# A change to a kernel

A Trainium2 kernel in raw Bass. Each change is traced through the code before it is run; then its result is given, and at the end why.

## The inputs

From the reference program:

~~~python
kernel_name = 'mk_xattn_seq_d2_seqx_r4_8c29da'
~~~

The reference program's inputs, by name, type and shape:

~~~text
x: float32 [2, 512, 320]
ctx_768: float32 [2, 1024, 192]
L0_xattn_w_q: float32 [320, 320]
L0_xattn_w_k: float32 [192, 320]
L0_xattn_w_v: float32 [192, 320]
L0_xattn_w_k_dis: float32 [192, 320]
L0_xattn_w_v_dis: float32 [192, 320]
L0_xattn_w_out: float32 [320, 320]
L0_xattn_b_out: float32 [320]
L1_xattn_Wq: float32 [320, 320]
L1_xattn_Wk: float32 [192, 320]
L1_xattn_Wv: float32 [192, 320]
L1_xattn_Wo: float32 [320, 320]
L1_xattn_bo: float32 [320]
~~~

## The kernel

This version passes the check below. Parts that the changes do not touch are left out, as marked.

~~~python
import concourse.bass as bass
import numpy as np
from concourse import mybir
from contextlib import ExitStack
ALU = mybir.AluOpType
ACT = mybir.ActivationFunctionType
AX = mybir.AxisListType
F32 = mybir.dt.float32
BF16 = mybir.dt.bfloat16
F32R = mybir.dt.float32r
def two_layer_cross_attention(nc, x, ctx_768, w_q0, w_k0, w_v0, w_kd0, w_vd0, w_out0, b_out0,
                              w_q1, w_k1, w_v1, w_o1, b_o1, out):
    B, SQ, DM = x.shape
    SK, DC = ctx_768.shape[1:]
    P = 128
    NT = B * SQ // P
    TB = NT // B
    NKT = SK // P
    H0, D0, NS, TOK = 8, 40, 3, 16
    SETS = (0, SK - TOK, TOK)
    KEY0 = NS * TOK
    COL0 = H0 * KEY0
    H1, D1, GH = 20, 16, 4
    GW = GH * D1
    GB = H1 // GH
    NG = B * GB
    CH = [(0, 128), (128, 128), (256, 64)]
    CC = [(0, 128), (128, 64)]
    HC = [(0, 3), (3, 3), (6, 2)]
    NPAIR = [(0, 0), (0, 1), (1, 0)]
    STK = len(NPAIR) * D1
# ... lines 32 to 38 stand in the diff
    NM = NG * UNITS
    STEPS = NG * NKT
# ... lines 41 to 70 stand in the diff
        last_in[bank] = u
    def ring():
        for n in range(35):
            yield n % 5
        n = 0
# ... lines 76 to 78 left out
    def place_all():
        m_ring = ring()
        fixed = {"tok": 3, "pT": 3, "x1": 4}
        x_at = 0
        for u in EARLY:
            if u[0] in ("w", "e0", "i0"):
                continue
            elif u[0] == "m":
                placed(u, next(m_ring))
            elif u[0] == "s":
                placed(u, 3 + u[1] % 3)
            elif u[0] == "s0":
                placed(u, u[1] % 3)
            elif u[0] in fixed:
                placed(u, fixed[u[0]])
            elif u[0] == "xT" and u[1] == 0:
                placed(u, u[2])
            else:
                placed(u, 5 + x_at % 3)
                x_at += 1
        for t in range(STEPS):
            for h in range(GH):
                n, m = LEAD + 4 * t + h, GH * (t + 1) + h
                if h == 3 and t in X_AT:
                    placed(X_AT[t], 7)
                if n < NM:
                    placed(("m", n), next(m_ring))
                if m < GH * STEPS:
# ... lines 107 to 115 stand in the diff
            placed(("fin", t), 2 + t % 2)
    place_all()
    order = [u for u in bank_of if u[0] in "kqv"]
    proj_no = {u: f for f, u in enumerate(order)}
    split_no = {u: k for k, u in enumerate(u for u in order if u[0] != "v")}
    k_parts = nc.dram_tensor("k_parts", [2, B * DM, SK], F32, kind="Internal").ap()
    q_parts = nc.dram_tensor("q_parts", [2, B * DM, SQ], F32, kind="Internal").ap()
    with ExitStack() as ctx:
        def sb(name, shape, dt=F32):
            return ctx.enter_context(nc.sbuf_tensor(name, shape, dt))
# ... lines 126 to 130 left out
        ident_f = sb("ident_f", [P, P])
        xs = sb("xs", [P, NT, DM])
        cs0, wq0, _, wk1, wv1, wout0 = passing(("cs0", [P, NKT, DC]), ("wq0", [P, 3, DM]), ("V_first_end", [P, 64]),
                                               ("wk1", [P, 2, DM]), ("wv1", [P, 2, DM]), ("wout0", [P, 3, DM]))
        V = sb("V", [P, NG, NKT, GW])
        wk0, wkd0, wv0, _, wvd0, wq1, mask_k, mask_v, _, x0Tl0 = passing(
# ... lines 137 to 139 left out
        KS = sb("KS", [P, BUF, PAIRS, SK], F32R)
        q0T0, x0T0 = passing(("q0T0", [P, 3, SQ]), ("x0T0", [P, 3, SQ]))
        QS = sb("QS", [P, BUF, PAIRS, SQ], F32R)
        cT0, cTl0 = passing(("cT0", [P, 2, SK]), ("cTl0", [P, 1, SK]))
        probs = sb("probs", [P, 2 * GH, SQ])
        xT0, xTl0 = passing(("xT0", [P, 3, SQ]), ("xTl0", [P, 2, SQ]))
        attn = sb("attn", [P, TB, NG, GW])
        VS = sb("VS", [P, 2, NKT, GH, 2 * D1])
        v0bd, tok, tokT, kvs = passing(("v0bd", [P, 3, B, COL0]), ("tok", [KEY0, B, DC]), ("tokT", [P, 2, B, NS, TOK]), ("kvs", [P, 2, DM]))
        cT1, cTl1 = passing(("cT1", [P, 2, SK]), ("cTl1", [P, 1, SK]))
        wo1h = sb("wo1h", [P, 3, DM])
        wo1l = sb("wo1l", [P, 3, DM])
        oT = sb("oT", [P, 2, 3, P])
        oTl = sb("oTl", [P, 2, 2, P])
        sb("rest_of_layer_one", [P, 320])
        x0T1, x0Tl1 = passing(("x0T1", [P, 3, SQ]), ("x0Tl1", [P, 2, SQ]))
        xT1 = sb("xT1", [P, 3, SQ])
        xTl1 = sb("xTl1", [P, 2, SQ])
        (wo1,) = passing(("wo1", [P, 3, DM]))
        wq0h = sb("wq0h", [P, 3, DM])
        wq0l = sb("wq0l", [P, 3, DM])
        wk1h, wk1l, wv1h, wv1l = (sb(name, [P, 2, DM]) for name in ("wk1h", "wk1l", "wv1h", "wv1l"))
        wq1h, wq1l = (sb(name, [P, 3, DM]) for name in ("wq1h", "wq1l"))
        q0T1 = sb("q0T1", [P, 3, SQ])
        cs1 = sb("cs1", [P, NKT, DC])
# ... lines 165 to 171 stand in the diff
        parts = sb("parts", [P, PB, 2, 512])
        o_raw = sb("o_raw", [P, SQ])
        o_turned = sb("o_turned", [P, SQ])
        bias0 = sb("bias0", [P, DM])
        bias1 = sb("bias1", [P, DM])
        o_rec = sb("o_rec", [P, TB * GH])
        mx = sb("mx", [P, BUF, UNITS])
        neg = sb("neg", [P, PAIRS, TB, 2])
        neg_p = sb("neg_p", [P, 2, 2, PAIRS, TB])
        mT = sb("mT", [2 * GH, SQ])
        ps = ctx.enter_context(nc.psum_tensor("ps", [P, 8, 512], F32))
        x0T, x0Tl, xT, xTl = (x0T0, x0T1), (x0Tl0, x0Tl1), (xT0, xT1), (xTl0, xTl1)
        q0T, cs, cT, cTl = (q0T0, q0T1), (cs0, cs1), (cT0, cT1), (cTl0, cTl1)
# ... lines 185 to 194 left out
        kv0_mm, kv_copied, kvT_mm, k0bd_made, v0bd_made = sem("kv0_mm"), sem("kv_copied"), sem("kvT_mm"), sem("k0bd_made"), sem("v0bd_made")
        u_mm, u_copied = sem("u_mm"), sem("u_copied")
        s0_mm, max0_done, sub0_done = sem("s0_mm"), sem("max0_done"), sem("sub0_done")
        exp0_done, sum0_done, rec0_done, norm0_done = sem("exp0_done"), sem("sum0_done"), sem("rec0_done"), sem("norm0_done")
        pT_mm, pT_copied = sem("pT_mm"), sem("pT_copied")
        xb_done, x1_mm, x1_added = sem("xb_done"), sem("x1_mm"), sem("x1_added")
        x1T_mm, x1T_copied, x1T_low, x1b_done = sem("x1T_mm"), sem("x1T_copied"), sem("x1T_low"), sem("x1b_done")
        w_high, w_low = sem("w_high"), sem("w_low")
# ... lines 203 to 205 left out
        stack_in = [sem(f"stack_in{j}") for j in range(BUF)]
# ... lines 207 to 214 left out
        split_weights = [(wq0, wq0h, wq0l, 2, wq0_in), (wk1, wk1h, wk1l, 1, wk1_in), (wq1, wq1h, wq1l, 2, wq1_in),
                         (wv1, wv1h, wv1l, 1, wv1_in), (wo1, wo1h, wo1l, 2, wo1_in)]
        WQ0, WK1, WQ1, WV1, WO1 = range(5)
        def products(w_cols, wh, wl, x_cols, xh, xl):
            whole = wh.shape[1] - 1
            pairs = []
            for k in range(whole):
                pairs += [(wh[:, k, w_cols], xh[:, k, x_cols]), (wh[:, k, w_cols], xl[:, k, x_cols]), (wl[:, k, w_cols], xh[:, k, x_cols])]
            pairs += [(wh[:, whole, w_cols], xh[:, whole, x_cols]), (wl[:, whole, w_cols], xh[:, whole, x_cols])]
            return [(a.bitcast(F32R), b.bitcast(F32R)) for a, b in pairs]
        def outputs_over_sums(g, o):
            dst = attn[:, :, g, :].rearrange("p q (h d) -> p q h d", d=D1)
            o = o.rearrange("p (m c) -> p m c", c=2 * D1)[:, :, 0:D1].rearrange("p (q h) d -> p q h d", q=TB)
            return dst, o, o_rec[:, :].rearrange("p (q h) -> p q h", q=TB).unsqueeze(3).to_broadcast([P, TB, GH, D1])
        def load_weight(eng, dst, w, rows, s):
            whole, rest = w.shape[0] // rows, w.shape[0] % rows
            eng.dma_start(dst[0:rows, 0:whole, :], w[0:whole * rows, :].rearrange("(c p) n -> p c n", p=rows)).then_inc(s, 16)
            eng.dma_start(dst[0:rest, whole, :], w[whole * rows:, :]).then_inc(s, 16)
        def local(t):
            return slice(t % TB * P, (t % TB + 1) * P)
# ... lines 235 to 237 left out
        def _(sp):
            xv = x.rearrange("b (t p) n -> b p t n", p=P)
            cv = ctx_768.rearrange("b (t p) n -> b p t n", p=P)
            sp.dma_start(xs[:, 0:TB, :], xv[0]).then_inc(x_in[0], 16)
# ... lines 242 to 245 left out
            load_weight(sp, wout0, w_out0, HC[0][1] * D0, wout0_in)
# ... lines 247 to 249 left out
            sp.dma_start(xs[:, TB:NT, :], xv[1]).then_inc(x_in[1], 16)
            sp.dma_start(cs1[:, :, :], cv[1]).then_inc(c_in[1], 16)
            def store(u):
                k = split_no[u]
                r0, n = CH[u[2]]
                rows = slice(u[1] * DM + r0, u[1] * DM + r0 + n)
                dst = q_parts[:, rows, :] if u[0] == "q" else k_parts[:, rows, u[3] * 512:u[3] * 512 + 512]
                sp.wait_ge(lo_done, k + 1)
                sp.dma_start(dst.rearrange("a r n -> r a n"), parts[0:n, k % PB, :, :]).then_inc(stored[k], 16)
            def load(g, stack, scratch, parts_of):
                for n, a in enumerate(parts_of):
                    for side, (r0, _) in enumerate(SIDES):
                        v = scratch[a, g * GW:(g + 1) * GW, :].rearrange("(p s d) n -> s d p n", s=2, d=D1)[side]
                        sp.dma_start(stack[r0 + n * D1:r0 + n * D1 + D1, g % BUF, :, :].bitcast(F32), v).then_inc(stack_in[g % BUF], 16)
            def load_k(g):
                for half in range(2):
                    sp.wait_ge(stored[split_no[("k", g // GB, g % GB // 2, half)]], 16)
                if g < BUF:
                    sp.wait_ge(ones_ready, g + 1)
                else:
                    sp.wait_ge(s_mm, (g - BUF + 1) * NKT * GH)
                load(g, KS, k_parts, [pk for _, pk in NPAIR])
            def load_q(g):
                sp.wait_ge(stored[split_no[("q", g // GB, g % GB // 2)]], 16)
                if g < BUF:
                    sp.wait_ge(s0_mm, TB)
                else:
                    sp.wait_ge(s_mm, (g - BUF + 1) * NKT * GH)
                load(g, QS, q_parts, [pq for pq, _ in NPAIR])
            def max_rows(g):
                sp.wait_ge(mT_copied, g + 1)
                for side, (r0, _) in enumerate(SIDES):
                    sp.dma_start(QS[r0 + STK:r0 + STK + 2, g % BUF, :, :].bitcast(F32), mT[side * GH:(side + 1) * GH, :]).then_inc(m_in, 16)
            def store_out(t):
                sp.wait_ge(fin_added, t + 1)
                sp.dma_start(out.rearrange("b (t p) n -> (b t) p n", p=P)[t], xs[:, t, :]).then_inc(out_done, 16)
            store(("k", 0, 0, 0))
            store(("k", 0, 0, 1))
# ... lines 288 to 297 stand in the diff
            max_rows(0)
            for t in range(STEPS):
                g, kt = t // NKT, t % NKT
                u = X_AT.get(t - 1, ("",))
                if u[0] in ("k", "q"):
                    store(u)
                elif u[0] == "fin":
                    store_out(u[1])
                if t == NKT:
                    sp.wait_ge(q0_mm, 2 * 3)
# ... lines 308 to 316 stand in the diff
        @block.gpsimd
        def _(pool):
            pool.memset(ident_f[:, :], 0.0).then_inc(id_step, 1)
            pool.memset(mask_k[:, :], 1.0).then_inc(mask_step, 1)
            pool.wait_ge(id_step, 1)
            pool.affine_select(out=ident_f[:, :], in_=ident_f[:, :], compare_op=ALU.not_equal, fill=1.0, base=0,
# ... lines 323 to 326 left out
            pool.affine_select(out=mk, in_=mk, compare_op=ALU.is_ge, fill=0.0, base=0,
                               pattern=[[-D0, 3], [0, KEY0]], channel_multiplier=1).then_inc(mask_step, 1)
            pool.wait_ge(mask_step, 2)
            pool.affine_select(out=mk, in_=mk, compare_op=ALU.is_ge, fill=0.0, base=D0 - 1,
                               pattern=[[D0, 3], [0, KEY0]], channel_multiplier=-1).then_inc(mask_step, 1)
# ... lines 332 to 334 left out
            pool.tensor_scalar(mv[:, :, TOK:2 * TOK], mk[:, :, TOK:2 * TOK], 1.0, None, ALU.mult).then_inc(mask_ready, 1)
            pool.memset(kvs[:, :, :], 0.0).then_inc(zero_ready, 1)
            pool.memset(v0bd[:, :, :, :], 0.0).then_inc(zero_ready, 1)
            def add_bias0(b):
                pool.wait_ge(x_in[b], 16)
                pool.wait_ge(xT_mm, 3 * b + 3)
                pool.wait_ge(bias_in, 32)
                xb = xs[:, b * TB:(b + 1) * TB, :]
# ... lines 343 to 354 stand in the diff
            pool.memset(VS[:, :, :, :, :], 1.0).then_inc(vs_ready, 1)
            normalise0(0)
            pool.wait_ge(kv0_mm, 2)
# ... lines 358 to 373 stand in the diff
                if g >= 2:
                    pool.wait_ge(pv_mm, (g - 1) * NKT)
                src = V[:, g, :, :].rearrange("p k (h d) -> p k h d", h=GH)
                pool.tensor_copy(VS[:, g % 2, :, :, 0:D1], src).then_inc(v_staged, 1)
            def neg_parts(g):
                pool.wait_ge(neg_made, 2 * g + 2)
                high, low = (neg_p[:, :, a, :, :].rearrange("x s p q -> x p q s") for a in range(2))
                pool.tensor_tensor(low, neg[:, :, :, :], high, ALU.subtract).then_inc(neg_done, 1)
# ... lines 382 to 384 left out
                pool.tensor_tensor(*outputs_over_sums(g, o_turned[:, :]), ALU.mult).then_inc(o_norm, 1)
            neg_parts(0)
            pool.wait_ge(vs_ready, 1)
            stage_v(0)
            for t in range(STEPS):
# ... lines 390 to 401 stand in the diff
        def _(act):
            load_weight(act, wq0, w_q0, P, wq0_in)
            for n, t0 in enumerate(SETS):
                act.dma_start(tok[n * TOK:(n + 1) * TOK, :, :], ctx_768[:, t0:t0 + TOK, :].rearrange("b t n -> t b n")).then_inc(tok_in, 16)
            act.dma_start(cs0[:, :, :], ctx_768.rearrange("b (t p) n -> b p t n", p=P)[0]).then_inc(c_in[0], 16)
            load_weight(act, wk1, w_k1, P, wk1_in)
            load_weight(act, wv1, w_v1, P, wv1_in)
            def weight_high(m):
                w, high, low, whole, w_in = split_weights[m]
                n = CH[2][1]
                act.wait_ge(w_in, 32)
                act.copy(high[:, 0:whole, :].bitcast(F32R), w[:, 0:whole, :]).then_inc(w_high, 1)
                act.copy(high[0:n, whole, :].bitcast(F32R), w[0:n, whole, :]).then_inc(w_high, 1)
                act.copy(high[n:2 * n, whole, :].bitcast(F32R), w[0:n, whole, :]).then_inc(w_high, 1)
            def x_high_part(b, c):
                n = CH[c][1]
                act.wait_ge(xT_mm, 3 * b + c + 1)
                act.copy(x0T[b][0:n, c, :].bitcast(F32R), ps[0:n, bank_of["xT", b, c], :]).then_inc(x_high, 1)
            def copy_q0(b, c):
                n = HC[c][1] * D0
                act.wait_ge(q0_mm, 3 * b + c + 1)
                act.copy(q0T[b][0:n, c, :], ps[0:n, bank_of["q0", b, c], :]).then_inc(q0_copied, 1)
            def copy_u(b, k):
                act.wait_ge(u_mm, 3 * b + k + 1)
                act.copy(U[:, b, k, :], ps[:, bank_of["U", b, k], 0:DM]).then_inc(u_copied, 1)
            def context_high(v):
# ... lines 428 to 430 left out
                act.copy(cT[v // 4][0:n, c, key_half(v)].bitcast(F32R), ps[0:n, bank_of["cT", v], :]).then_inc(cT_copied, 1)
            def copy_kv0(kv):
                act.wait_ge(kv0_mm, kv + 1)
                act.wait_ge(zero_ready, 1)
                for b in range(B):
                    rows = slice(b * HALF, b * HALF + KEY0)
# ... lines 437 to 443 stand in the diff
                    act.wait_ge(x1_mm, t - 1)
                act.copy(pT[:, t % 2, :], ps[:, bank_of["pT", t], 0:COL0]).then_inc(pT_copied, 1)
            def x1_high(t):
                act.wait_ge(x1T_mm, t + 1)
                bank = ps[:, bank_of["x1T", t], :]
                act.copy(xT[t // TB][:, 0:2, local(t)].bitcast(F32R), bank[:, 0:2 * P].rearrange("p (c n) -> p c n", c=2)).then_inc(x1T_copied, 1)
                act.copy(xT[t // TB][0:64, 2, local(t)].bitcast(F32R), bank[0:64, 2 * P:3 * P]).then_inc(x1T_copied, 1)
# ... lines 451 to 454 left out
            def take_high(u):
                k = split_no[u]
                n = CH[u[2]][1]
                act.wait_ge(proj_mm, proj_no[u] + 1)
                if k >= PB:
                    act.wait_ge(stored[k - PB], 16)
                act.copy(parts[0:n, k % PB, 0, :].bitcast(F32R), ps[0:n, bank_of[u], :]).then_inc(hi_done, 1)
            def copy_mT(g):
# ... lines 463 to 465 left out
                act.copy(mT[:, :], ps[0:2 * GH, bank_of["neg", g], :]).then_inc(mT_copied, 1)
            def exp(m):
# ... lines 468 to 471 left out
                act.activation(probs[:, t % 2 * GH + h, :], ps[:, bank_of["s", m], :], ACT.Exp, scale=float(D1) ** -0.5).then_inc(exp_done, 1)
# ... lines 473 to 482 left out
            def copy_final(t):
# ... lines 484 to 486 left out
                bank = ps[:, bank_of["ft", t], :]
                act.copy(oT[:, t % 2, 0:2, :].bitcast(F32R), bank[:, 0:2 * P].rearrange("p (c n) -> p c n", c=2)).then_inc(fT_copied, 1)
                act.copy(oT[0:64, t % 2, 2, :].bitcast(F32R), bank[0:64, 2 * P:3 * P]).then_inc(fT_copied, 1)
            def leave(u):
                if u[0] == "w":
                    weight_high(u[1])
                elif u[0] == "xT":
# ... lines 494 to 496 left out
                elif u[0] == "q0":
                    copy_q0(u[1], u[2])
                elif u[0] == "U":
                    copy_u(u[1], u[2])
                elif u[0] == "cT":
                    context_high(u[1])
                elif u[0] == "e0":
                    exp0(u[1])
                elif u[0] == "pT":
                    copy_pT(u[1])
                elif u[0] == "x1T":
# ... lines 508 to 512 left out
                elif u[0] == "neg":
# ... lines 514 to 516 left out
                elif u[0] == "ft":
# ... lines 518 to 522 left out
            for t in range(STEPS):
                g, kt = t // NKT, t % NKT
                if kt == 0 and g > 0:
# ... lines 526 to 529 left out
                if t in X_AT:
                    leave(X_AT[t])
                if t in E0_AT:
                    exp0(E0_AT[t])
                if t == WO1_AT:
                    act.wait_ge(proj_mm, len(order))
                    weight_high(WO1)
            copy_o(NG - 1)
            for t in range(TB, NT):
                copy_final(t)
        @block.vector
        def _(dve):
            def x_low_part(b, c):
                n = CH[c][1]
                low = x0Tl[b][:, c, :] if c < 2 else x0T[b][n:2 * n, 2, :]
                dve.wait_ge(x_high, 3 * b + c + 1)
                dve.tensor_tensor(low.bitcast(F32R), ps[0:n, bank_of["xT", b, c], :], x0T[b][0:n, c, :], ALU.subtract).then_inc(x_low, 1)
            def weight_low(m):
                w, high, low, whole, _ = split_weights[m]
                n = CH[2][1]
                dve.wait_ge(w_high, 3 * m + 3)
                dve.tensor_tensor(low[:, 0:whole, :].bitcast(F32R), w[:, 0:whole, :], high[:, 0:whole, :], ALU.subtract).then_inc(w_low, 1)
                dve.tensor_tensor(low[0:n, whole, :].bitcast(F32R), w[0:n, whole, :], high[0:n, whole, :], ALU.subtract).then_inc(w_low, 1)
                dve.tensor_tensor(low[n:2 * n, whole, :].bitcast(F32R), w[0:n, whole, :], high[0:n, whole, :], ALU.subtract).then_inc(w_low, 1)
            def context_low(v):
# ... lines 555 to 557 left out
                low = cTl[v // 4][:, 0, key_half(v)] if c == 0 else cT[v // 4][n:2 * n, 1, key_half(v)]
                dve.tensor_tensor(low.bitcast(F32R), ps[0:n, bank_of["cT", v], :], cT[v // 4][0:n, c, key_half(v)],
                                  ALU.subtract).then_inc(cT_low, 1)
            def block_diagonal(kv):
                made, mask = ((k0bd_made, mask_k), (v0bd_made, mask_v))[kv]
# ... lines 563 to 566 left out
                for c, (h0, nh) in enumerate(HC):
                    n = nh * D0
                    src = ps[0:n, bank_of["kvT", kv], c * P:(c + 1) * P].rearrange("p (b k) -> p b k", b=B)[:, :, 0:KEY0]
                    dst = v0bd[0:n, c, :, h0 * KEY0:(h0 + nh) * KEY0] if kv else k0bd[0:n, c, :, 0:nh * KEY0]
                    dve.tensor_tensor(dst.rearrange("p b (h k) -> p b h k", h=nh),
                                      src.unsqueeze(2).to_broadcast([n, B, nh, KEY0]),
                                      mask[0:n, 0:nh * KEY0].rearrange("p (h k) -> p h k", h=nh).unsqueeze(1).to_broadcast([n, B, nh, KEY0]),
                                      ALU.mult).then_inc(made, 1)
            def below_max0(t):
                sc = ps[:, bank_of["s0", t], 0:COL0].rearrange("p (g k) -> p g k", k=TOK)
# ... lines 577 to 590 stand in the diff
                    dve.wait_ge(norm0_done, t - 1)
                dve.reciprocal(rec0[:, t % 2, :], sum0[:, t % 2, :]).then_inc(rec0_done, 1)
            def add_x1(t):
                dve.wait_ge(x1_mm, t + 1)
                dve.wait_ge(xb_done, t // TB + 1)
                dve.tensor_tensor(xs[:, t, :], ps[:, bank_of["x1", t], 0:DM], xs[:, t, :], ALU.add).then_inc(x1_added, 1)
            def x1_low(t):
                bank = ps[:, bank_of["x1T", t], :]
                dve.wait_ge(x1T_copied, 2 * t + 2)
                dve.tensor_tensor(xTl[t // TB][:, :, local(t)].bitcast(F32R), bank[:, 0:2 * P].rearrange("p (c n) -> p c n", c=2),
                                  xT[t // TB][:, 0:2, local(t)], ALU.subtract).then_inc(x1T_low, 1)
                dve.tensor_tensor(xT[t // TB][64:P, 2, local(t)].bitcast(F32R), bank[0:64, 2 * P:3 * P], xT[t // TB][0:64, 2, local(t)],
                                  ALU.subtract).then_inc(x1T_low, 1)
            def leave_rest(u):
                k = split_no[u]
                n = CH[u[2]][1]
                dve.wait_ge(hi_done, k + 1)
                dve.tensor_tensor(parts[0:n, k % PB, 1, :].bitcast(F32R), ps[0:n, bank_of[u], :], parts[0:n, k % PB, 0, :],
                                  ALU.subtract).then_inc(lo_done, 1)
            def maximum(n):
                g, u = n // UNITS, n % UNITS
                at = u - u % 2 + 1 - u % 2
                dve.wait_ge(max_mm, n + 1)
                dve.tensor_reduce(mx[:, g % BUF, at:at + 1], ps[:, bank_of["m", n], :], AX.X, ALU.max).then_inc(max_done, 1)
            def negate(g):
# ... lines 616 to 619 left out
                halves = mx[:, g % BUF, :].rearrange("x (p q h s) -> x p q s h", p=PAIRS, q=TB, h=2)
                dve.tensor_reduce(neg_p[:, :, 0, :, :].bitcast(F32R).rearrange("x s p q -> x p q s"), halves, AX.X, ALU.max,
                                  negate=True).then_inc(neg_made, 1)
                dve.tensor_reduce(neg[:, :, :, :], halves, AX.X, ALU.max, negate=True).then_inc(neg_made, 1)
            def invert_sums(g, o):
                dve.reciprocal(o_rec[:, :], o.rearrange("p (m c) -> p m c", c=2 * D1)[:, :, D1]).then_inc(o_rec_done, 1)
            def final_low(t):
                bank = ps[:, bank_of["ft", t], :]
                dve.wait_ge(fT_copied, 2 * t + 2)
                dve.tensor_tensor(oTl[:, t % 2, :, :].bitcast(F32R), bank[:, 0:2 * P].rearrange("p (c n) -> p c n", c=2),
                                  oT[:, t % 2, 0:2, :], ALU.subtract).then_inc(fT_low, 1)
                dve.tensor_tensor(oT[64:P, t % 2, 2, :].bitcast(F32R), bank[0:64, 2 * P:3 * P], oT[0:64, t % 2, 2, :],
                                  ALU.subtract).then_inc(fT_low, 1)
            def final(t):
                dve.wait_ge(fin_mm, t + 1)
                dve.wait_ge(x1b_done, t + 1)
                dve.tensor_tensor(xs[:, t, :], ps[:, bank_of["fin", t], 0:DM], xs[:, t, :], ALU.add).then_inc(fin_added, 1)
            def copy_tokens():
                dve.wait_ge(tok_mm, 1)
                for c, (_, n) in enumerate(CC):
# ... lines 640 to 647 stand in the diff
                    copy_tokens()
                elif u[0] == "kvT":
                    block_diagonal(u[1])
                elif u[0] == "cT":
                    context_low(u[1])
                elif u[0] == "s0":
                    below_max0(u[1])
                elif u[0] == "i0":
                    invert0(u[1])
                elif u[0] == "x1":
                    add_x1(u[1])
                elif u[0] == "x1T":
# ... lines 660 to 664 left out
                elif u[0] == "ft":
                    final_low(u[1])
                elif u[0] == "fin":
# ... lines 668 to 670 left out
                if u == ("m", UNITS - 1):
                    negate(0)
            for t in range(STEPS):
                g, kt = t // NKT, t % NKT
                for n in range(LEAD + 4 * t, min(LEAD + 4 * t + 4, NM)):
# ... lines 676 to 685 stand in the diff
                    dve.wait_ge(turned_copied, g)
                    if g > 1:
                        dve.wait_ge(o_norm, g - 1)
# ... lines 689 to 696 stand in the diff
            invert_sums(g, o)
            dve.wait_ge(o_rec_done, NG)
            dve.tensor_tensor(*outputs_over_sums(g, o), ALU.mult).then_inc(o_norm, 1)
            final_low(TB)
            for t in range(TB, NT):
# ... lines 702 to 705 left out
        def _(pe):
            def mm_chain(dst, pairs, s=None):
                for n, (l, r) in enumerate(pairs):
# ... lines 709 to 712 left out
            def evacuated(u):
                kind = u[0]
                if kind == "xT":
# ... lines 716 to 720 left out
                elif kind == "kvT":
                    pe.wait_ge((k0bd_made, v0bd_made)[u[1]], 3)
                elif kind == "q0":
                    pe.wait_ge(q0_copied, 3 * u[1] + u[2] + 1)
                elif kind == "U":
                    pe.wait_ge(u_copied, 3 * u[1] + u[2] + 1)
                elif kind == "cT":
# ... lines 728 to 732 left out
                elif kind == "s0":
                    pe.wait_ge(sub0_done, u[1] + 1)
                elif kind == "pT":
                    pe.wait_ge(pT_copied, u[1] + 1)
                elif kind == "x1":
                    pe.wait_ge(x1_added, u[1] + 1)
                elif kind == "x1T":
# ... lines 740 to 746 left out
                elif kind == "neg":
# ... lines 748 to 750 left out
                elif kind == "ft":
                    pe.wait_ge(fT_low, 2 * u[1] + 2)
                elif kind == "fin":
# ... lines 754 to 758 left out
            def turn_x(b, c):
                pe.wait_ge(x_in[b], 16)
                bank = free_bank(("xT", b, c))
                r0, n = CH[c]
                for k in range(TB):
                    m = pe.transpose(ps[0:n, bank, k * P:(k + 1) * P], xs[:, b * TB + k, r0:r0 + n], ident_f[:, :])
                m.then_inc(xT_mm, 1)
            def turn_tokens():
                pe.wait_ge(tok_in, 16 * NS)
                bank = free_bank(("tok",))
                for c, (r0, n) in enumerate(CC):
                    for b in range(B):
                        at = (c * B + b) * KEY0
                        m = pe.transpose(ps[0:n, bank, at:at + KEY0], tok[:, b, r0:r0 + n], ident_f[0:KEY0, 0:KEY0])
                m.then_inc(tok_mm, 1)
            def turn_keys_values0(kv):
                pe.wait_ge(kv_copied, 2 * kv + 2)
                bank = free_bank(("kvT", kv))
                rows = HALF + KEY0
                for c, (h0, nh) in enumerate(HC):
                    m = pe.transpose(ps[0:nh * D0, bank, c * P:c * P + rows], kvs[0:rows, kv, h0 * D0:(h0 + nh) * D0], ident_f[0:rows, 0:rows])
                m.then_inc(kvT_mm, 1)
            def keys_values0(kv):
# ... lines 782 to 785 left out
                for k, (_, n) in enumerate(CC):
                    for b in range(B):
                        for w, s0, s1 in ((dis, 0, 2), (anat, 2, 3)):
                            r0 = b * HALF + s0 * TOK
                            m = pe.matmul(ps[r0:r0 + (s1 - s0) * TOK, bank, 0:DM], tokT[0:n, k, b, s0:s1, :].rearrange("p s k -> p (s k)"), w[0:n, k, :],
                                          start=(k == 0), stop=(k == 1))
                m.then_inc(kv0_mm, 1)
            def queries0(b, c):
                pe.wait_ge(w_low, 3 * WQ0 + 3)
                pe.wait_ge(x_low, 3 * b + 3)
                bank = free_bank(("q0", b, c))
                h0, nh = HC[c]
                mm_chain(ps[0:nh * D0, bank, :],
                         products(slice(h0 * D0, (h0 + nh) * D0), wq0h, wq0l, slice(0, SQ), x0T[b], x0Tl[b]), q0_mm)
            def scores0(t):
                pe.wait_ge(q0_copied, 3 * (t // TB) + 3)
                pe.wait_ge(k0bd_made, 3)
                bank = free_bank(("s0", t))
                for c, (h0, nh) in enumerate(HC):
                    n = nh * D0
                    m = pe.matmul(ps[:, bank, h0 * KEY0:(h0 + nh) * KEY0], q0T[t // TB][0:n, c, local(t)],
                                  k0bd[0:n, c, t // TB, 0:nh * KEY0], start=True, stop=True)
                m.then_inc(s0_mm, 1)
            def values_out(b, k):
                pe.wait_ge(v0bd_made, 3)
                pe.wait_ge(wout0_in, 32)
                bank = free_bank(("U", b, k))
                cs_in = [c for c, (h0, nh) in enumerate(HC) if h0 * KEY0 < (k + 1) * P and (h0 + nh) * KEY0 > k * P]
                mm_chain(ps[:, bank, 0:DM],
                         [(v0bd[0:HC[c][1] * D0, c, b, k * P:(k + 1) * P], wout0[0:HC[c][1] * D0, c, :]) for c in cs_in], u_mm)
            def turn_p(t):
# ... lines 817 to 823 stand in the diff
                pe.wait_ge(u_copied, 3 * (t // TB) + 3)
                bank = free_bank(("x1", t))
                mm_chain(ps[:, bank, 0:DM], [(pT[:, t % 2, k * P:(k + 1) * P], U[:, t // TB, k, :]) for k in range(3)], x1_mm)
            def turn_x1(t):
                pe.wait_ge(x1_added, t + 1)
                bank = free_bank(("x1T", t))
                for c, (r0, n) in enumerate(CH):
                    m = pe.transpose(ps[0:n, bank, c * P:(c + 1) * P], xs[:, t, r0:r0 + n], ident_f[:, :])
                m.then_inc(x1T_mm, 1)
            def turn_context(v):
                r0, n = CC[v % 2]
                pe.wait_ge(c_in[v // 4], 16)
                bank = free_bank(("cT", v))
                for k in range(4):
                    m = pe.transpose(ps[0:n, bank, k * P:(k + 1) * P], cs[v // 4][:, v % 4 // 2 * 4 + k, r0:r0 + n], ident_f[:, :])
                m.then_inc(cT_mm, 1)
            def project(u):
                b = u[1]
                bank = free_bank(u)
                if u[0] == "k":
                    _, _, c, h = u
                    r0, n = CH[c]
                    pe.wait_ge(w_low, 3 * WK1 + 3)
                    pe.wait_ge(cT_low, 4 * b + 4)
                    mm_chain(ps[0:n, bank, :], products(slice(r0, r0 + n), wk1h, wk1l, slice(h * 512, h * 512 + 512), cT[b], cTl[b]), proj_mm)
                elif u[0] == "v":
                    _, _, t = u
                    pe.wait_ge(w_low, 3 * WV1 + 3)
                    pe.wait_ge(cT_low, 4 * b + 4)
                    pairs = products(slice(0, DM), wv1h, wv1l, slice(t * P, (t + 1) * P), cT[b], cTl[b])
                    mm_chain(ps[:, bank, 0:DM], [(x_part, w_part) for w_part, x_part in pairs], proj_mm)
                else:
                    _, _, c = u
                    r0, n = CH[c]
                    pe.wait_ge(w_low, 3 * WQ1 + 3)
                    pe.wait_ge(x1T_low, 2 * TB * (b + 1))
                    mm_chain(ps[0:n, bank, :], products(slice(r0, r0 + n), wq1h, wq1l, slice(0, SQ), xT[b], xTl[b]), proj_mm)
            def neg_rows(g):
                pe.wait_ge(neg_done, g + 1)
                bank = free_bank(("neg", g))
                for qt in range(TB):
                    m = pe.transpose(ps[0:2 * GH, bank, qt * P:(qt + 1) * P], neg_p[:, :, :, :, qt].rearrange("x s a p -> x (s a p)"), ident_f[:, :])
                m.then_inc(mT_mm, 1)
            def turn_o(g):
                pe.wait_ge(o_copied, g + 1)
                bank = free_bank(("turn", g))
                for qt in range(TB):
                    m = pe.transpose(ps[:, bank, qt * P:(qt + 1) * P], o_raw[:, qt * P:(qt + 1) * P], ident_f[:, :])
                m.then_inc(oT_mm, 1)
            def final_turn(t):
                b, qt = t // TB, t % TB
                pe.wait_ge(o_norm, (b + 1) * GB)
                bank = free_bank(("ft", t))
                for c in range(2):
                    pe.transpose(ps[:, bank, c * P:(c + 1) * P], attn[:, qt, b * GB + 2 * c:b * GB + 2 * c + 2, :].rearrange("p g n -> p (g n)"), ident_f[:, :])
                pe.transpose(ps[0:64, bank, 2 * P:3 * P], attn[:, qt, b * GB + 4, :], ident_f[:, :]).then_inc(fT_mm, 1)
            def final_mm(t):
                pe.wait_ge(w_low, 3 * WO1 + 3)
                pe.wait_ge(fT_low, 2 * t + 2)
                bank = free_bank(("fin", t))
                mm_chain(ps[:, bank, 0:DM], [(x_part, w_part) for w_part, x_part in
                                             products(slice(0, DM), wo1h, wo1l, slice(0, P), oT[:, t % 2, :, :], oTl[:, t % 2, :, :])], fin_mm)
            def unit(u):
                if u[0] == "m":
                    max_scores(u[1])
                elif u[0] == "s":
                    scores(u[1])
                elif u[0] == "tok":
                    turn_tokens()
                elif u[0] == "s0":
                    scores0(u[1])
                elif u[0] == "kvp":
                    keys_values0(u[1])
                elif u[0] == "kvT":
                    turn_keys_values0(u[1])
                elif u[0] == "q0":
                    queries0(u[1], u[2])
                elif u[0] == "U":
                    values_out(u[1], u[2])
                elif u[0] == "pT":
                    turn_p(u[1])
                elif u[0] == "x1":
                    outputs0(u[1])
                elif u[0] == "x1T":
                    turn_x1(u[1])
                elif u[0] == "xT":
                    turn_x(u[1], u[2])
                elif u[0] == "cT":
                    turn_context(u[1])
                elif u[0] == "neg":
                    neg_rows(u[1])
                elif u[0] == "turn":
                    turn_o(u[1])
                elif u[0] == "ft":
                    final_turn(u[1])
                elif u[0] == "fin":
                    final_mm(u[1])
                elif u[0] in ("k", "q", "v"):
                    project(u)
            def max_scores(n):
                g, u = n // UNITS, n % UNITS
                pair, qt, half, rows = u // (4 * TB), u // 4 % TB, u // 2 % 2, SIDES[1 - u % 2][1]
                if u == 0:
                    pe.wait_ge(stack_in[g % BUF], (g // BUF + 1) * LOAD)
                bank = free_bank(("m", n))
                pe.matmul(ps[:, bank, :], QS[rows, g % BUF, pair, qt * P:(qt + 1) * P], KS[rows, g % BUF, pair, half * 512:half * 512 + 512],
                          start=True, stop=True).then_inc(max_mm, 1)
            def scores(m):
                g, kt, h = m // (GH * NKT), m // GH % NKT, m % GH
                r0 = SIDES[h % 2][0]
                rows = slice(r0, r0 + STK + 2)
                if kt == 0 and h == 0:
                    pe.wait_ge(m_in, (g + 1) * 32)
                bank = free_bank(("s", m))
                pe.matmul(ps[:, bank, :], KS[rows, g % BUF, h // 2, kt * P:(kt + 1) * P], QS[rows, g % BUF, h // 2, :],
                          start=True, stop=True).then_inc(s_mm, 1)
            def values(t):
                g, kt = t // NKT, t % NKT
                pe.wait_ge(exp_done, GH * t + GH)
                if kt == 0:
                    pe.wait_ge(v_staged, g + 1)
                    free_bank(("pv", g))
                for h in range(GH):
                    m = pe.matmul(ps[2 * D1 * h:2 * D1 * (h + 1), bank_of["pv", g], :], VS[:, g % 2, kt, h, :],
                                  probs[:, t % 2 * GH + h, :], start=(kt == 0), stop=(kt == NKT - 1))
                m.then_inc(pv_mm, 1)
            pe.wait_ge(id_ready, 1)
            for n in range(WARM):
                pe.matmul(ps[:, 7, 0:P], ident_f[:, :], ident_f[:, :], start=True, stop=True)
            for u in EARLY:
                unit(u)
            for t in range(STEPS):
# ... lines 956 to 962 left out
                    if not first and n + h < NM:
                        max_scores(n + h)
                for h in range(3):
                    pair(h)
                if t in X_AT:
# ... lines 968 to 977 stand in the diff
                if t + 1 < NT:
                    final_turn(t + 1)
                final_mm(t)
_INS = ['x', 'ctx_768', 'L0_xattn_w_q', 'L0_xattn_w_k', 'L0_xattn_w_v', 'L0_xattn_w_k_dis', 'L0_xattn_w_v_dis',
        'L0_xattn_w_out', 'L0_xattn_b_out', 'L1_xattn_Wq', 'L1_xattn_Wk', 'L1_xattn_Wv', 'L1_xattn_Wo', 'L1_xattn_bo']
_OUTS = [((2, 512, 320), 'float32')]
def kernel(**inputs):
# ... lines 985 to 994 left out
    for i, (shape, dtype) in enumerate(_OUTS):
# ... lines 996 to 1001 left out
~~~

## The check

Each version is built for the chip and then run in the instruction-level simulator with its race detector on. The run must end, and the outputs must be finite and agree with the reference within bounds. A version can fail by a data race, a semaphore race, a deadlock, NaN or inf, wrong values, a read of memory that it has not written, or a refusal by the build. The simulator fills memory that was never written with NaN and refuses most reads of bytes that still belong to an earlier tile.

## Change 1, to the kernel above

~~~diff
--- before.py
+++ after.py
@@ -32,7 +32,7 @@
     HALF = P // 2
     PAIRS = GH // 2
     SIDES = [(0, slice(0, STK)), (HALF, slice(HALF, HALF + STK))]
-    PB = 3
+    PB = 4
     BUF = 3
     UNITS = GH * TB * 2
     LEAD = 44
@@ -41,30 +41,29 @@
     LOAD = 16 * 2 * 2 * len(NPAIR)
     WARM = 12
     EARLY = ([("xT", 0, 0), ("xT", 0, 1), ("xT", 0, 2), ("tok",), ("w", 0), ("kvp", 0), ("kvT", 0), ("kvp", 1), ("q0", 0, 0), ("q0", 0, 1), ("q0", 0, 2),
-              ("kvT", 1), ("s0", 0), ("s0", 1), ("e0", 0), ("cT", 0), ("i0", 0), ("cT", 1), ("s0", 2), ("e0", 1), ("w", 1), ("i0", 1), ("cT", 2), ("cT", 3),
-              ("U", 0, 0), ("e0", 2), ("pT", 0), ("i0", 2), ("U", 0, 1), ("U", 0, 2), ("s0", 3), ("e0", 3), ("pT", 1), ("x1", 0), ("k", 0, 0, 0),
-              ("i0", 3), ("pT", 2), ("x1", 1), ("x1T", 0), ("k", 0, 0, 1), ("w", 2), ("pT", 3), ("x1", 2), ("x1T", 1), ("x1", 3), ("x1T", 2),
-              ("U", 1, 0), ("x1T", 3), ("U", 1, 1), ("q", 0, 0), ("U", 1, 2)]
-             + [("xT", 1, c) for c in range(3)] + [("cT", v) for v in range(4, 8)] + [("w", 3), ("k", 0, 1, 0), ("k", 0, 1, 1)])
-    AFTER_PAIR = {0: ("q", 0, 1), 1: ("k", 0, 2, 0), 2: ("k", 0, 2, 1), 4: ("q", 0, 2), 15: ("neg", 0)}
-    AFTER_PAIR.update({n: ("v", 0, t) for t, n in enumerate((3, 5, 6, 7, 8, 10, 11, 13))})
-    AFTER_PAIR.update({n: ("q0", 1, c) for c, n in enumerate((16, 17, 18))})
+              ("kvT", 1), ("s0", 0), ("s0", 1), ("e0", 0), ("cT", 0), ("i0", 0), ("cT", 1), ("U", 0, 0), ("s0", 2), ("e0", 1), ("U", 0, 1), ("pT", 0),
+              ("i0", 1), ("U", 0, 2), ("e0", 2), ("cT", 2), ("i0", 2), ("pT", 1), ("cT", 3), ("s0", 3), ("x1", 0), ("e0", 3), ("w", 1), ("pT", 2), ("i0", 3),
+              ("x1", 1), ("x1T", 0), ("k", 0, 0, 0), ("pT", 3), ("w", 2), ("x1", 2), ("x1T", 1), ("k", 0, 0, 1), ("x1", 3), ("x1T", 2),
+              ("U", 1, 0), ("x1T", 3), ("U", 1, 1), ("U", 1, 2), ("q", 0, 0), ("w", 3)]
+             + [("xT", 1, c) for c in range(3)] + [("cT", v) for v in range(4, 8)] + [("k", 0, 1, 0), ("k", 0, 1, 1), ("q", 0, 1)])
+    AFTER_PAIR = {0: ("k", 0, 2, 0), 2: ("k", 0, 2, 1), 4: ("q", 0, 2), 18: ("neg", 0)}
+    AFTER_PAIR.update({n: ("v", 0, t) for t, n in enumerate((1, 3, 5, 6, 7, 8, 9, 10))})
+    AFTER_PAIR.update({n: ("q0", 1, c) for c, n in enumerate((12, 14, 16))})
     for n in range(LEAD // 2):
         EARLY += [("m", 2 * n), ("m", 2 * n + 1)] + ([AFTER_PAIR[n]] if n in AFTER_PAIR else [])
         EARLY += {19: [("s", 0), ("s", 1)], 21: [("s", 2), ("s", 3)]}.get(n, [])
-    S0_AT = {0: 4, 2: 5, 4: 6, 6: 7}
-    X1_AT = {5: 4, 7: 5, 10: 6, 11: 7}
     X_AT = {NKT * g + 5: ("neg", g + 1) for g in range(NG - 1)}
     X_AT.update({NKT * (g + 1): ("turn", g) for g in range(NG - 1)})
-    X_AT.update({4: ("pT", 4), 6: ("pT", 5), 9: ("pT", 6), 10: ("pT", 7), 7: ("x1T", 4), 11: ("x1T", 5), 12: ("x1T", 6), 14: ("x1T", 7)})
-    X_AT.update({15: ("k", 1, 0, 0), 17: ("k", 1, 0, 1), 18: ("q", 1, 0), 34: ("k", 1, 1, 0), 35: ("k", 1, 1, 1), 36: ("q", 1, 1),
-                 38: ("k", 1, 2, 0), 39: ("k", 1, 2, 1), 41: ("q", 1, 2)})
-    X_AT.update({step: ("v", 1, t) for t, step in enumerate((19, 20, 22, 23, 25, 26, 28, 30))})
-    X_AT.update({44: ("ft", 0), 46: ("fin", 0), 47: ("ft", 1), 50: ("fin", 1), 51: ("ft", 2), 54: ("fin", 2), 55: ("ft", 3), 58: ("fin", 3)})
-    E0_AT = {0: 4, 2: 5, 4: 6, 6: 7}
-    I0_AT = {1: 4, 3: 5, 5: 6, 7: 7}
-    X1B_AT = {8: 4, 12: 5, 13: 6, 15: 7}
-    WO1_AT = 42
+    X_AT.update({0: ("s0", 4), 1: ("s0", 5), 2: ("s0", 6), 3: ("s0", 7), 4: ("pT", 4), 6: ("pT", 5), 7: ("x1", 4), 9: ("pT", 6), 10: ("x1", 5),
+                 11: ("x1T", 4), 12: ("pT", 7), 14: ("x1", 6), 15: ("x1T", 5), 17: ("x1", 7), 18: ("x1T", 6), 19: ("x1T", 7),
+                 20: ("k", 1, 0, 0), 22: ("k", 1, 0, 1), 23: ("q", 1, 0), 35: ("k", 1, 1, 0), 36: ("k", 1, 1, 1), 38: ("q", 1, 1),
+                 43: ("k", 1, 2, 0), 44: ("k", 1, 2, 1), 46: ("q", 1, 2), 54: ("ft", 0), 55: ("fin", 0), 57: ("ft", 1), 58: ("fin", 1),
+                 59: ("ft", 2), 60: ("fin", 2), 62: ("ft", 3), 63: ("fin", 3)})
+    X_AT.update({step: ("v", 1, t) for t, step in enumerate((25, 26, 27, 28, 30, 31, 33, 34))})
+    E0_AT = {1: 4, 2: 5, 3: 6, 7: 7}
+    I0_AT = {2: 4, 3: 5, 4: 6, 8: 7}
+    X1B_AT = {12: 4, 16: 5, 19: 6, 20: 7}
+    WO1_AT = 48
     bank_of, before, last_in = {}, {}, {}
     def placed(u, bank):
         bank_of[u], before[u] = bank, last_in.get(bank)
@@ -107,9 +106,6 @@
                     placed(("s", m), 3 + m % 3)
             if t % NKT == 0:
                 placed(("pv", t // NKT), 6)
-            for what, at in (("s0", S0_AT), ("x1", X1_AT)):
-                if t in at:
-                    placed((what, at[t]), next(m_ring))
         placed(("turn", NG - 1), 7)
         for t in range(TB, NT):
             placed(("ft", t), t % 2)
@@ -165,7 +161,7 @@
         k0bd = sb("k0bd", [P, 3, B, 3 * KEY0])
         U = sb("U", [P, B, 3, DM])
         pT = sb("pT", [P, 2, COL0])
-        d0 = sb("d0", [P, 3, COL0])
+        d0 = sb("d0", [P, 4, COL0])
         max0 = sb("max0", [P, 2, H0 * NS])
         sum0 = sb("sum0", [P, 2, H0 * NS])
         rec0 = sb("rec0", [P, 2, H0 * NS])
@@ -288,10 +284,13 @@
             load_k(0)
             store(("q", 0, 0))
             load_q(0)
+            store(("k", 0, 1, 0))
+            store(("k", 0, 1, 1))
             load_k(1)
+            store(("q", 0, 1))
             load_q(1)
-            for u in (("k", 0, 1, 0), ("k", 0, 1, 1), ("k", 0, 2, 0), ("k", 0, 2, 1), ("q", 0, 1)):
-                store(u)
+            store(("k", 0, 2, 0))
+            store(("k", 0, 2, 1))
             load_k(2)
             load_q(2)
             store(("q", 0, 2))
@@ -308,9 +307,9 @@
                     load_weight(sp, wo1, w_o1, P, wo1_in)
                 if kt == 6 and g + 1 < NG:
                     max_rows(g + 1)
-                if kt == 7 and g + BUF < NG:
-                    load_k(g + BUF)
-                    load_q(g + BUF)
+                if kt == 0 and g > 0 and g + 2 < NG:
+                    load_k(g + 2)
+                    load_q(g + 2)
             for t in range(TB, NT):
                 store_out(t)
             sp.wait_ge(out_done, 16 * NT)
@@ -343,12 +342,22 @@
                 pool.tensor_tensor(xb, xb, bias0[:, :].unsqueeze(1).to_broadcast([P, TB, DM]), ALU.add).then_inc(xb_done, 1)
             def normalise0(t):
                 pool.wait_ge(rec0_done, t + 1)
-                e = d0[:, t % 3, :].rearrange("p (g k) -> p g k", k=TOK)
+                e = d0[:, t % 4, :].rearrange("p (g k) -> p g k", k=TOK)
                 rb = rec0[:, t % 2, :].unsqueeze(2).to_broadcast([P, H0 * NS, TOK])
                 pool.tensor_tensor(e, e, rb, ALU.mult).then_inc(norm0_done, 1)
             def add_bias1(t):
                 pool.wait_ge(x1T_mm, t + 1)
                 pool.tensor_tensor(xs[:, t, :], xs[:, t, :], bias1[:, :], ALU.add).then_inc(x1b_done, 1)
+            def weight_low(m):
+                w, high, low, whole, _ = split_weights[m]
+                n = CH[2][1]
+                pool.wait_ge(w_high, 3 * m + 3)
+                pool.tensor_tensor(low[:, 0:whole, :].bitcast(F32R), w[:, 0:whole, :], high[:, 0:whole, :], ALU.subtract).then_inc(w_low, 1)
+                pool.wait_ge(w_low, 3 * m + 1)
+                pool.tensor_tensor(low[0:n, whole, :].bitcast(F32R), w[0:n, whole, :], high[0:n, whole, :], ALU.subtract).then_inc(w_low, 1)
+                pool.wait_ge(w_low, 3 * m + 2)
+                pool.tensor_tensor(low[n:2 * n, whole, :].bitcast(F32R), w[0:n, whole, :], high[0:n, whole, :], ALU.subtract).then_inc(w_low, 1)
+                pool.wait_ge(w_low, 3 * m + 3)
             def ones(j):
                 pool.memset(KS[:, j, :, :].bitcast(F32), 1.0).then_inc(ones_ready, 1)
             add_bias0(0)
@@ -358,16 +367,18 @@
             ones(0)
             normalise0(1)
             normalise0(2)
+            weight_low(WK1)
             normalise0(3)
-            for t in range(3):
+            add_bias1(0)
+            weight_low(WQ1)
+            pool.wait_ge(v0bd_made, 3)
+            pool.wait_ge(w_low, 3 * WQ1 + 3)
+            ones(1)
+            for t in range(1, TB):
                 add_bias1(t)
-            pool.wait_ge(w_high, 3 * WQ1 + 3)
-            pool.wait_ge(w_low, 3 * WQ1 + 3)
-            pool.wait_ge(v0bd_made, 3)
-            ones(1)
+            weight_low(WV1)
             pool.wait_ge(q0_mm, 3)
             ones(2)
-            add_bias1(3)
             add_bias0(1)
             def stage_v(g):
                 pool.wait_ge(v_copied, (g // GB + 1) * NKT)
@@ -390,12 +401,14 @@
                 g, kt = t // NKT, t % NKT
                 if t in I0_AT:
                     normalise0(I0_AT[t])
-                if kt == 1 and g + 1 < NG:
-                    stage_v(g + 1)
                 if kt == 2 and g > 0:
                     divide(g - 1)
+                if kt == 5 and g + 1 < NG:
+                    stage_v(g + 1)
                 if t in X1B_AT:
                     add_bias1(X1B_AT[t])
+                if t == WO1_AT:
+                    weight_low(WO1)
                 if kt == 4 and g + 1 < NG:
                     neg_parts(g + 1)
         @block.scalar
@@ -437,7 +450,7 @@
                     act.copy(kvs[rows, kv, :], ps[rows, bank_of["kvp", kv], 0:DM]).then_inc(kv_copied, 1)
             def exp0(t):
                 act.wait_ge(sub0_done, t + 1)
-                act.activation(d0[:, t % 3, :], d0[:, t % 3, :], ACT.Exp, scale=float(D0) ** -0.5).then_inc(exp0_done, 1)
+                act.activation(d0[:, t % 4, :], d0[:, t % 4, :], ACT.Exp, scale=float(D0) ** -0.5).then_inc(exp0_done, 1)
             def copy_pT(t):
                 act.wait_ge(pT_mm, t + 1)
                 if t >= 2:
@@ -577,14 +590,14 @@
                 dve.wait_ge(s0_mm, t + 1)
                 dve.tensor_reduce(max0[:, t % 2, :], sc, AX.X, ALU.max).then_inc(max0_done, 1)
                 dve.wait_ge(max0_done, t + 1)
-                if t >= 3:
-                    dve.wait_ge(pT_mm, t - 2)
-                dve.tensor_tensor(d0[:, t % 3, :].rearrange("p (g k) -> p g k", k=TOK), sc,
+                if t >= 4:
+                    dve.wait_ge(pT_mm, t - 3)
+                dve.tensor_tensor(d0[:, t % 4, :].rearrange("p (g k) -> p g k", k=TOK), sc,
                                   max0[:, t % 2, :].unsqueeze(2).to_broadcast([P, H0 * NS, TOK]),
                                   ALU.subtract).then_inc(sub0_done, 1)
             def invert0(t):
                 dve.wait_ge(exp0_done, t + 1)
-                dve.tensor_reduce(sum0[:, t % 2, :], d0[:, t % 3, :].rearrange("p (g k) -> p g k", k=TOK),
+                dve.tensor_reduce(sum0[:, t % 2, :], d0[:, t % 4, :].rearrange("p (g k) -> p g k", k=TOK),
                                   AX.X, ALU.add).then_inc(sum0_done, 1)
                 dve.wait_ge(sum0_done, t + 1)
                 if t >= 2:
@@ -640,8 +653,8 @@
                     src = ps[0:n, bank_of["tok",], c * B * KEY0:(c + 1) * B * KEY0].rearrange("p (b s k) -> p b s k", b=B, s=NS)
                     dve.tensor_copy(tokT[0:n, c, :, :, :], src).then_inc(tok_copied, 1)
             def leave(u):
-                if u[0] == "w":
-                    weight_low(u[1])
+                if u == ("w", WQ0):
+                    weight_low(WQ0)
                 elif u[0] == "xT":
                     x_low_part(u[1], u[2])
                 elif u[0] == "tok":
@@ -676,10 +689,6 @@
                     maximum(n)
                 if kt == 4 and g + 1 < NG:
                     negate(g + 1)
-                if t in S0_AT:
-                    below_max0(S0_AT[t])
-                if t in X1_AT:
-                    add_x1(X1_AT[t])
                 if t in X_AT:
                     leave(X_AT[t])
                 if kt == 1 and g > 0:
@@ -689,8 +698,6 @@
                     invert_sums(g - 1, o_turned[:, :])
                 if t in I0_AT:
                     invert0(I0_AT[t])
-                if t == WO1_AT:
-                    weight_low(WO1)
             g, o = NG - 1, ps[:, bank_of["turn", NG - 1], :]
             dve.wait_ge(o_norm, g)
             dve.wait_ge(oT_mm, NG)
@@ -817,7 +824,7 @@
                 pe.wait_ge(norm0_done, t + 1)
                 bank = free_bank(("pT", t))
                 for k in range(3):
-                    m = pe.transpose(ps[:, bank, k * P:(k + 1) * P], d0[:, t % 3, k * P:(k + 1) * P], ident_f[:, :])
+                    m = pe.transpose(ps[:, bank, k * P:(k + 1) * P], d0[:, t % 4, k * P:(k + 1) * P], ident_f[:, :])
                 m.then_inc(pT_mm, 1)
             def outputs0(t):
                 pe.wait_ge(pT_copied, t + 1)
@@ -968,10 +975,6 @@
                     unit(X_AT[t])
                 pair(3)
                 values(t)
-                if t in S0_AT:
-                    unit(("s0", S0_AT[t]))
-                if t in X1_AT:
-                    unit(("x1", X1_AT[t]))
             turn_o(NG - 1)
             final_turn(TB)
             for t in range(TB, NT):
~~~

### Trace

1. Hunks in order.
   - `PB` 3→4 grows `parts`. `EARLY`, `AFTER_PAIR` and `X_AT` are reordered; s0 and x1 of batch 1 move into `X_AT` (bank 7), q0 of batch 1 to pairs 12, 14, 16, neg 0 to pair 18. `E0_AT`, `I0_AT`, `X1B_AT` and `WO1_AT` are retimed.
   - The m_ring placing of s0/x1 is dropped.
   - `d0` goes 3→4 slots, with every `t % 3` becoming `t % 4`.
   - SP interleaves stores and loads; `load_k/load_q(g + 2)` run at kt 0.
   - Pool gains `weight_low` (WK1, WQ1, WV1, WO1), moves `ones` and `add_bias1`, and runs `stage_v` at kt 5.
   - DVE keeps only WQ0 and loses the S0/X1/WO1 blocks. PE loses its S0/X1 blocks.

2. Space, in floats per partition, from the printed allocations. V 5120, ident 128, xs 2560, KS 6144, QS 3072, probs 4096, attn 2560, VS 2048 give 25728. wo1h through the rest give 3520, xT1+xTl1 2560, the weight halves 1920+2560+1920, q0T1 and cs1 3072: 41280. k0bd 864, U 1920, pT 768, d0 1536, three statistics 144, parts 4096, o_raw and o_turned 1024, biases 640, small ones 160, mT 512: 52944. That is 211776 bytes against about 208 KiB = 212992. It fits by about 1,200 bytes; lines 126 to 130 are unseen.

3. Do any `X_AT` keys collide? neg takes 5, 13, 21, ..., 69; turn takes 8, 16, ..., 72. The new keys are 0–4, 6, 7, 9–12, 14, 15, 17–20, 22, 23, 35, 36, 38, 43, 44, 46, 54, 55, 57–60, 62, 63 and, for v, 25–28, 30, 31, 33, 34. All are distinct, so no unit is lost.

4. Who drains bank 7 for s0 and x1? PE runs `unit(X_AT[t])`, DVE runs `leave(X_AT[t])` with branches `below_max0` and `add_x1`, and `evacuated` waits on `sub0_done` and `x1_added`. `place_all` places X_AT at h == 3, before that m; PE runs it before `pair(3)`. The orders agree.

5. The layer-0 chain of batch 1. s0 4..7 run at steps 0..3, exp0 at 1, 2, 3, 7, invert0 and normalise0 at 2, 3, 4, 8, pT at 4, 6, 9, 12, x1 at 7, 10, 14, 17, x1T at 11, 15, 18, 19. invert0(4) at step 2 needs exp0 from ACT step 1, which needs `sub0_done` 5 from DVE step 0. copy_pT(6) waits `x1_mm` 5, given at step 7; copy_pT(7) waits 6, given at step 10. q of batch 1 at 23 needs `x1T_low` 16, complete after step 19. No backward edge appears.

6. Can d0's slot be overwritten early? For t = 4, `dve.wait_ge(pT_mm, t - 3)` asks for pT 0, the last reader of slot 0; for t = 7 it asks for four. For t = 3 the slot is fresh. Exp, sum, normalise and transpose all index by 4, which closes it.

7. `w_low` now has two incrementing engines. Might `pe.wait_ge(w_low, 3 * WQ0 + 3)` be met by Pool? Pool's first new increment follows `normalise0(2)`, which waits `rec0_done` 3. That follows s0, which follows `q0_copied`, which follows q0, which PE issued only after w_low reached 3. Pool's first increment is therefore always the fourth, and its own waits for 3m+1, 3m+2 and 3m+3 order the rest. The semaphore is sound.

8. Is the Pool subtract legal and fed? All operands are SBUF; wk1, wq1, wv1 and wo1 were waited for by ACT before `w_high`, and Pool waits `w_high` 3m+3. The third op reads partitions 0–63 and writes 64–127. The Trainium skill's GPSIMD page says each core works on its native 16 partitions; it does not say that an output may start elsewhere than the inputs, nor that it may not. The F32R output on Pool is likewise unaddressed. The shift remains a residual doubt, not a shown fault.

9. Early deadlock check on Pool. `weight_low(WK1)` needs `w_high` 6 from ACT's ("w", 1), which follows e0 3, needing only s0 3. pT 2 needs norm0 3, already given. `normalise0(3)` follows, so pT 3 is served. `add_bias1(0)` needs x1T 0, which PE runs before k000. k000 needs w_low 6, given. `weight_low(WQ1)` needs ("w", 2), which ACT reaches after copying pT 3; norm0 4 was already given. `weight_low(WV1)` needs ("w", 3) after q 0 0, which needs w_low 9. The order is acyclic.

10. Overlaid memory, taking `passing` to place names under the next `sb` (its body is unseen; the sizes match). KS slot 1 holds wvd0, wq1 and the masks: `ones(1)` waits `v0bd_made` 3 and w_low 9, and kv0_mm 2 was waited before. Slot 2 holds x0Tl0: `q0_mm` 3 is kept. V's second half holds wk1, wv1, wout0: v of batch 1 follows w_low 12, and U 1 precedes it on PE. cT1 over v0bd: cT 4 comes after U 1 2 in `EARLY`. wo1h and wo1l over cT1: ACT waits `proj_mm` for all projections at 48, the last at 46, and Pool's wo1l write waits `w_high` 15. probs over cT0: s 0 follows every batch-0 projection. xT1 over x0T1: q0 of batch 1 ends at pair 16.

11. SP. Split numbers run k000, k001, q00, k010, k011, q01, k020, k021, q02, matching the stores, so `lo_done, k + 1` names the right unit. Slot 4 % 4 = 0 waits stored[0]. At t = 8, `load_k(3)` waits s_mm 32; score 31 was issued at PE step 6, while group 3's first maximum is m 96 at step 13. At t = 24, load 5 follows the store of q 1 0 (step 23) in the same SP iteration. At t = 56, load 9 has k 1 2 (43, 44) and q 1 2 (46). g = 1..7 loads groups 3..9: complete.

12. `stage_v` at kt 5: g+1 = 5 falls at step 37, and v of batch 1 ends at step 34; values(40) waits `v_staged` 6. VS reuse keeps `pv_mm (g - 1) * NKT`. `weight_low(WO1)` on Pool at step 48 precedes fin 0 at 55, which waits w_low 15. `add_bias1` 4..7 at 12, 16, 19, 20 follow their x1T steps.

13. Weighing. No race, cycle or unwritten read was found. The riskiest new access is Pool's increment and shifted write in `weight_low`; its ordering closes with `pool.wait_ge(w_high, 3 * m + 3)` and the rec0 chain of step 7, while its partition shift and the narrow space margin stay as residual doubts. The forecast is that the version passes.

Verdict before the run: it passes the check (chance of passing: 77 in 100).

### Result

The version passed the check. It also gave the right result on a Trainium2 chip.

## Why change 1 passed

A near version failed with a data race:

~~~text
RaceCondition: Serialization hazard (Pool instruction with Q7 core 0 writing SBUF partitions 64-79 then Pool instruction with Q7 core 4 writing SBUF partitions 64-79): the earlier instruction is Pool instruction #23 and engine Pool is only synchronized with Pool instructions through #22 when the current instruction issues; two Q7 cores both reading, or both writing, the same 16 SBUF partitions at the same time can corrupt data and hang the Pool engine (seen on trn2 hardware). Make the Pool engine wait for the earlier instruction's completion before it issues the current one.
Earlier instruction:
[cut]
~~~

From that version to this one:

~~~diff
--- before.py
+++ after.py
@@ -308,7 +308,7 @@
                 if kt == 6 and g + 1 < NG:
                     max_rows(g + 1)
-                if kt == 7 and g + BUF < NG:
-                    load_k(g + BUF)
-                    load_q(g + BUF)
+                if kt == 0 and g > 0 and g + 2 < NG:
+                    load_k(g + 2)
+                    load_q(g + 2)
             for t in range(TB, NT):
                 store_out(t)
@@ -358,4 +358,5 @@
                 pool.wait_ge(w_low, 3 * m + 2)
                 pool.tensor_tensor(low[n:2 * n, whole, :].bitcast(F32R), w[0:n, whole, :], high[0:n, whole, :], ALU.subtract).then_inc(w_low, 1)
+                pool.wait_ge(w_low, 3 * m + 3)
             def ones(j):
                 pool.memset(KS[:, j, :, :].bitcast(F32), 1.0).then_inc(ones_ready, 1)
~~~

The easiest place to break is the last subtract of Pool's `weight_low`. It writes `low[n:2 * n, whole, :]` with n = 64, so its output starts at partition 64 and Q7 core 0 writes 64-79. A full 128-partition Pool instruction has core 4 on those same partitions.

The Trainium skill's GPSIMD page says consecutive Pool instructions are not a barrier between cores. The message supplies the rule that decides the case: two cores both reading, or both writing, the same 16 partitions must be kept apart by a completion wait.

Here `pool.wait_ge(w_low, 3 * m + 3)` ends `weight_low`, so the shifted write finishes before the next Pool instruction issues. The near version lacks that line. Its message has Pool synchronized only through #22 when a later instruction follows #23, which fits the earlier `pool.wait_ge(w_low, 3 * m + 2)`.

The pair is likely the last subtract of `weight_low(WK1)` and the multiply of `normalise0(3)`. The `rec0_done` wait there is on a Vector semaphore and does not cover that subtract. `weight_low(WQ1)` was covered even there by the explicit `pool.wait_ge(w_low, 3 * WQ1 + 3)` before `ones(1)`. `WV1` has no such line before `ones(2)`; that case was not run. The SP load hunk does not bear on this race.

The trace in hindsight. The forecast was right, but the trace never named this hazard. Step 7 counted the 3m+3 wait only as semaphore order, and step 8 left the 0–63 to 64–127 shift as "a residual doubt".

Step 13 is false: "its ordering closes with `pool.wait_ge(w_high, 3 * m + 3)` and the rec0 chain". Those waits precede the subtracts. The line that orders the shifted write against the next Pool instruction is `pool.wait_ge(w_low, 3 * m + 3)`.

The other counts hold: 52944 floats, 211776 bytes, a margin of about 1,200, and the step tables. Step 2 rested on left-out lines 126 to 130, and step 10 on the unseen body of `passing`. The pass, on the chip too, settles the doubts about space, the partition shift and the F32R output on Pool.

To carry over. When work moves to Pool and an output starts at a partition other than 0, work out which Q7 core touches which 16 partitions, and check that the next Pool instruction waits for that write's completion, including after the helper's last instruction.
